# A change to a kernel

A Trainium2 kernel in Tile. Each change is traced through the code before it is run; then its result is given, and at the end why.

## The kernel

This version passes the check below. Parts that the changes do not touch are left out, as marked.

~~~python
from contextlib import ExitStack
import concourse.bass as bass
import concourse.tile as tile
from concourse import mybir
from concourse._compat import with_exitstack
F32 = mybir.dt.float32
F32R = mybir.dt.float32r
BF16 = mybir.dt.bfloat16
I8 = mybir.dt.int8
I32 = mybir.dt.int32
AF = mybir.ActivationFunctionType
ALU = mybir.AluOpType
AX = mybir.AxisListType
PSUM = bass.MemoryType.PSUM
P = 128
S = 4096
C = 256
NT = S // P
NB = S // 512
MASKED = -1e30
LN_EPS = 1e-5
V_N = 16 * 17 + 15
AHEAD = 4
HIGH = -4096
ROUND = 12582912.0
K_ID = 0
K_ONE = K_ID + P
K_RANK = K_ONE + 1
K_N = K_RANK + 8
C_QK = 0
C_KQ = C_QK + P
C_N = C_KQ + P
D_INC = 0
D_CH = D_INC + P
D_N = D_CH + 4
LEAD = 21
RATE = 48 / 60
KEPT = 9
A_N = 4 * 2 * 2 * 512
B_W = {3: 384, 2: 384, 1: 384, 0: 256}
B_AT = {3: A_N, 2: A_N + 4 * 384, 1: A_N + 8 * 384, 0: A_N + 12 * 384}
W_N = A_N + 12 * 384 + 4 * 256
def _constants():
    import numpy as np
    i = np.arange(P)
    a, b = i[:, None], i[None, :]
    chunk = (a // 32) == (b // 32)
    k = np.zeros((P, K_N), np.float32)
    k[:, K_ID : K_ID + P] = np.eye(P)
    k[:, K_ONE] = (i % 32) == 16
    k[:, K_RANK : K_RANK + 8] = 8 - np.arange(8)
    causal = np.zeros((P, C_N), np.float32)
    causal[:, C_QK : C_QK + P] = np.where(b > a, MASKED, 0.0)
    causal[:, C_KQ : C_KQ + P] = np.where(a > b, MASKED, 0.0)
    delta = np.zeros((P, D_N), np.float32)
    delta[:, D_INC : D_INC + P] = chunk & (a <= b)
    delta[:, D_CH : D_CH + 4] = ((i[:, None] // 32) == np.arange(4)[None, :]) / 32.0
    f = np.float32
    freq = f(1.0) / f(10000.0) ** (np.arange(0, 64, 2, dtype=f) / f(64))
    ang = np.arange(S, dtype=f)[:, None] * freq[None, :]
    trig = np.concatenate([np.cos(ang), np.sin(ang)], axis=1).astype(f)
    return {"const_k": k, "const_causal": causal, "const_delta": delta, "const_trig": trig}
def _straightest(low, high):
    path, n = [float(low[0])], len(low) - 1
    while len(path) <= n:
        x, y = len(path) - 1, path[-1]
        least, most, at_least, at_most = -1e9, 1e9, n, n
        for z in range(x + 1, n + 1):
            a, b = (low[z] - y) / (z - x), (high[z] - y) / (z - x)
            if a > most:
                at, slope = at_most, most
                break
            if b < least:
                at, slope = at_least, least
                break
            if a >= least:
                least, at_least = a, z
            if b <= most:
                most, at_most = b, z
        else:
            at, slope = at_least, max(least, 0.0)
        path += [y + slope * (w - x) for w in range(x + 1, at + 1)]
    return path
class _Net:
# ... lines 85 to 87 left out
    def t(self, pool, shape, tag, dt=F32, bufs=None):
        self.n += 1
        more = {} if bufs is None else {"bufs": bufs}
        return pool.tile(shape, dt, tag=tag, name=f"{tag}_{self.n}", **more)
# ... lines 92 to 107 left out
    def mm(self, out, lhsT, rhs, start=True, skip=False):
        self.tc.keep_in_program_order(
            self.nc.tensor.matmul(out, lhsT, rhs, start=start, stop=True, skip_group_check=skip)
        )
    def setup(self):
# ... lines 113 to 117 left out
        self.identb = self.t(cp, [P, P], "identb", BF16)
        nc.vector.tensor_copy(self.identb, self.ident)
        self.mhalf = self.t(cp, [P, 8], "mhalf")
        nc.vector.memset(self.mhalf, -0.5)
    def modulations(self, wp, pp):
        nc = self.nc
        wms, scbs = [], []
        for layer in range(2):
# ... lines 126 to 131 left out
            scbs.append(scb)
            rows = self.o[:, 12 * layer : 12 * layer + 12, :].rearrange("p n c -> p (n c)")
            wms.append(rows.rearrange("p (k n) -> p k n", k=2))
# ... lines 135 to 140 left out
        def made(layer, two):
# ... lines 142 to 145 left out
            for n, name in enumerate((("sa", "ca"), ("ga", "sb"), ("cb", "gb"))[two]):
# ... lines 147 to 151 left out
                own = self.o[:, 26, :].rearrange("p (k q) -> p k q", k=2)
                self.dv(
                    nc.vector.tensor_tensor(
                        own, row.rearrange("p (k q) -> p k q", q=P), eye.to_broadcast([P, 2, P]), ALU.mult
                    )
                )
                self.dv(nc.vector.tensor_reduce(col, own, AX.X, ALU.add))
# ... lines 159 to 166 left out
    def signed(self, m, name, row, layer):
# ... lines 168 to 170 left out
        self.dv(nc.vector.tensor_scalar(sign, g, 0.0, 2.0, ALU.is_ge, ALU.mult))
# ... lines 172 to 176 left out
    def attention(self):
# ... lines 178 to 180 left out
        self.kts = [[self.t((self.keys, ap_)[i], [P, S], f"kt{i}{p}", F32R) for p in range(2)] for i in range(2)]
        self.causal = self.t(ap_, [P, C_N], "causal", BF16)
        nc.gpsimd.dma_start(out=self.causal, in_=a["const_causal"])
        dp = self.ctx.enter_context(tc.tile_pool(name="halves", bufs=1, space=bass.MemoryType.DRAM))
        self.kd = self.t(dp, [3 * C, S], "kd")
        self.qd = self.t(dp, [3 * C, S], "qd")
        self.masks = []
        for at in (C_QK, C_KQ):
            self.masks.append(self.t(ap_, [P, 4, P], f"mask{at}", BF16))
        self.mxs = [self.t(ap_, [P, 4, 4, 2 + NB], f"mx{i}") for i in range(2)]
        for m in self.mxs:
            nc.gpsimd.memset(m, MASKED)
        steps = [(0, T) for T in range(4)]
        for g in range(3):
            steps += [(g, 7), (g + 1, 0), (g, 6), (g + 1, 1), (g, 5), (g, 4), (g + 1, 2), (g + 1, 3)]
        self.steps = steps + [(3, T) for T in (7, 6, 5, 4)]
        with ExitStack() as c:
            e = c.enter_context
            self.qp = e(tc.tile_pool(name="q", bufs=AHEAD))
            self.rowp = e(tc.tile_pool(name="rowp", bufs=2))
            self.ps_m = e(tc.tile_pool(name="ps_m", bufs=2, space=PSUM))
            self.order_maxima()
            self.attn_inputs()
            self.pexp = e(tc.tile_pool(name="pexp", bufs=10))
            self.small = e(tc.tile_pool(name="asmall", bufs=2))
            self.early = e(tc.tile_pool(name="early", bufs=2))
            self.ps_e = e(tc.tile_pool(name="ps_e", bufs=3, space=PSUM))
            self.ps_o = e(tc.tile_pool(name="ps_o", bufs=1, space=PSUM))
            self.interleave()
    def order_maxima(self):
        steps = self.steps
        self.halves_of = [2 * (4 * T + 3) for _, T in steps]
        order = []
        for k, n in enumerate(self.halves_of):
            order += [(k, False)] * 3 + ([(k - 1, True)] if k else []) + [(k, False)] * (n - 3)
        order.append((len(steps) - 1, True))
        self.order = order
        self.need = [order.index((k, True)) + 1 for k in range(len(steps))]
        self.first = [order.index((k, False)) for k in range(len(steps))] + [len(order)]
        self.streams, self.q, self.done = {}, {}, 0
    def ahead(self, upto):
        while self.done < upto:
            k, _ = self.order[self.done]
            if k not in self.streams:
                self.streams[k] = iter(self.maxima(*self.steps[k], k))
            next(self.streams[k])()
            self.done += 1
    def interleave(self):
        steps, need, first, order, ahead = self.steps, self.need, self.first, self.order, self.ahead
        start = [sum(self.halves_of[:k]) for k in range(len(steps) + 1)]
        last = {g: max(i for i, step in enumerate(steps) if step[0] == g) for g, _ in steps}
        low, high = [self.done] * (start[-1] + 1), [len(order)] * (start[-1] + 1)
        for k in range(len(steps)):
            for at in range(max(start[k] - 4, 0), len(low)):
                low[at] = max(low[at], need[k])
            for at in range(start[k], start[k + 1] + 1):
                loaded = k + AHEAD - (k > 0 and at < start[k] + 4)
                high[at] = min(high[at], first[min(loaded, len(steps))])
        pace = _straightest(low, [max(h, l) for h, l in zip(high, low)])
        self.load_keys(1)
        values, tail = None, None
        later, count = [], 0
        for i, (g, T) in enumerate(steps):
            if i and i + AHEAD - 1 < len(steps):
                self.load_queries(*steps[i + AHEAD - 1])
            for of, at in last.items():
                if at == i - 1 and of + 2 < 4:
                    self.load_keys(of + 2)
            ahead(need[i])
            if i == len(steps) - 4:
                self.mixture_vectors()
            if i == len(steps) - 2:
                later = self.mixture_early()
            for n, (logits, made) in enumerate(self.weighted(g, T)):
                for half in range(2):
                    logits[half]()
                    ahead(round(pace[start[i] + 2 * n + half + 1]))
                    if half and tail is not None:
                        tail()
                        tail = None
                    if values is not None:
                        tail = values(half) or tail
                values = made
                count += 1
                if later and count % 3 == 0:
                    later.pop(0)()
        for f in later:
            f()
        values(0)
        values(1)()
    def load_keys(self, g, b=None):
        cols = slice(0, S) if b is None else slice(512 * b, 512 * (b + 1))
        for h in range(4):
            pair, par = divmod(h, 2)
            r = 48 * (4 * g + h)
            self.nc.sync.dma_start(
                out=self.kts[g % 2][pair][64 * par : 64 * par + 48, cols].bitcast(F32),
                in_=self.kd[r : r + 48, cols],
            )
    def load_queries(self, g, T):
        cols = slice(512 * T, 512 * (T + 1))
        qs = [self.t(self.qp, [P, 512], f"q{pair}", F32R) for pair in range(2)]
        for h in range(4):
            pair, par = divmod(h, 2)
            r = 48 * (4 * g + h)
            self.nc.sync.dma_start(
                out=qs[pair][64 * par : 64 * par + 48, :].bitcast(F32), in_=self.qd[r : r + 48, cols]
            )
        self.q[g, T] = qs
    def attn_inputs(self):
        nc, tc, a = self.nc, self.tc, self.a
        gate = self.t(self.ctx_attn, [P, NT], "gate")
        with tc.tile_pool(name="aw", bufs=1) as wp, tc.tile_pool(name="ain", bufs=2) as ip, tc.tile_pool(
            name="aps", bufs=4, space=PSUM
        ) as pp:
            xs = a["L0_attn_x"].rearrange("o (n p) c -> p (o n) c", p=P)
            x4s, chains = {}, {}
            def load_block(b):
# ... lines 299 to 354 left out
            def block_moments(b):
                if b < NB:
                    chains[b] = moments(x4s[b], 4, "a")
            def block_applied(b):
                if b < NB:
                    applied(x4s[b], 4, *chains.pop(b), "a")
            def block(b):
# ... lines 362 to 382 left out
                def drift_by_channel():
                    pt = self.t(pp, [P, 512], "ps")
                    for s in range(4):
                        self.tp(pt[:, s * P : (s + 1) * P], more["hd"][:, s, :], self.ident)
                    more["gel"] = gel = self.t(ip, [P, 512], "gel")
                    nc.scalar.activation(gel, pt, AF.Gelu, bias=lnb, scale=lng)
                def drifted():
                    pd = self.t(pp, [16, 512], "ps")
                    self.mm(pd, w2b, more["gel"])
                    more["g16"] = g16 = self.t(ip, [16, 512], "g16", bufs=1)
                    nc.scalar.activation(g16, pd, AF.Gelu, bias=gbias, scale=gw1)
                def gates():
                    pg = self.t(pp, [P, 4], "ps")
                    for s in range(4):
                        self.mm(pg[:, s : s + 1], more["g16"][:, s * P : (s + 1) * P], gw2)
                    self.dv(nc.vector.tensor_copy(glog[:, 4 * b : 4 * b + 4], pg))
                def halves(dst, w, bias, scale, kinds, ch):
                    ps = self.t(pp, [P, 512], "ps")
                    for k in range(2):
                        self.mma(ps, w[:, k, ch * P : (ch + 1) * P], hT[:, k, :], k, 2)
                    full = self.t(ip, [P, 512], "full")
                    nc.scalar.activation(full, ps, AF.Identity, bias=bias[:, ch : ch + 1], scale=scale)
                    high = self.t(ip, [P, 512], "high")
                    self.dv(
                        nc.vector.tensor_scalar(high.bitcast(I32), full.bitcast(I32), HIGH, None, ALU.bitwise_and)
                    )
                    nc.gpsimd.tensor_tensor(full, full, high, ALU.subtract)
                    rows = dst[3 * P * ch : 3 * P * (ch + 1), cols].rearrange("(c i) n -> c i n", i=3)
                    for i, of in kinds:
                        nc.sync.dma_start(out=rows[:, i, :], in_=(high, full)[of])
                def keys(ch):
                    halves(self.kd, wk, bk, 1.0, ((0, 0), (1, 1), (2, 0)), ch)
                def queries(ch):
                    halves(self.qd, wq, bq, 0.25, ((0, 0), (1, 0), (2, 1)), ch)
                def weighed(s2):
                    ps = self.t(pp, [P, 2, C], "ps")
                    for s in range(2):
                        at = (2 * s2 + s) * P
                        for k in range(2):
                            self.mma(ps[:, s, :], hT[:, k, at : at + P], wv[:, k, :], k, 2)
                    for s in range(2):
                        self.dv(
                            nc.vector.tensor_tensor(
                                self.values(4 * b + 2 * s2 + s),
                                ps[:, s, :].rearrange("p (h d) -> p h d", d=16),
                                bv.rearrange("p (h d) -> p h d", d=16),
                                ALU.add,
                            )
                        )
                return [
                    [lambda: by_channel(0)],
                    [lambda: by_channel(1)],
                    [drift],
                    [lambda: keys(0), drift_applied],
                    [lambda: keys(1), lambda: self.load_keys(0, b)],
                    [drift_by_channel, lambda: block_moments(b + 1)],
                    [lambda: queries(0)],
                    [drifted, lambda: block_applied(b + 1)],
                    [lambda: queries(1), lambda: b < AHEAD and self.load_queries(*self.steps[b])],
                    [gates],
                    [lambda: weighed(0), lambda: b + 2 < NB and load_block(b + 2)],
                    [lambda: weighed(1)],
                ]
            self.dv(nc.vector.memset(self.kts[0][0].bitcast(F32), 1.0))
            block_moments(0)
            made(0, 0)
            block_applied(0)
            small_weights()
            for four, at in zip(self.masks, (C_QK, C_KQ)):
                self.dv(nc.scalar.copy(four, self.causal[:, at : at + P].unsqueeze(1).to_broadcast([P, 4, P])))
            self.dv(nc.gpsimd.memset(self.kts[0][1].bitcast(F32), 1.0))
            ones = self.vall[:, :, 0 : 16 * 17].rearrange("p n (h d) -> p n h d", d=17)[:, :, :, 16]
            nc.gpsimd.memset(ones, 1.0)
            nc.gpsimd.memset(self.vall[:, :, 16 * 17 :], 1.0)
            others = [lambda: made(0, 1), lambda: made(0, 2)] + [lambda t=t: made(1, t) for t in range(3)]
            slots, total = 12 * (NB - 1), self.first[AHEAD]
            for b in range(NB):
                if b == 1:
                    for kt in self.kts[1]:
                        self.dv(nc.gpsimd.memset(kt.bitcast(F32), 1.0))
                for n, parts in enumerate(block(b)):
                    for f in parts:
                        f()
                    if b == 0 and n >= 3 and others:
                        others.pop(0)()
                    due = total * max(12 * (b - 1) + n + 1, 0) // slots
                    self.ahead(min(due, self.first[min(max(b - (n < 4), 0), AHEAD)]))
            nc.scalar.activation(gate, glog, AF.Tanh, bias=gb2)
            for n in range(NT):
                v = self.values(n)
                nc.gpsimd.tensor_scalar(v, v, gate[:, n : n + 1], 1.0, ALU.mult, ALU.mult)
    def values(self, n):
        return self.vall[:, n, 0 : 16 * 17].rearrange("p (h d) -> p h d", d=17)[:, :, 0:16]
    def maxima(self, g, T, k):
        nc = self.nc
        kts, qs = self.kts[g % 2], self.q[g, T]
        mx = self.mxs[k % 2]
        pieces = []
        def add(pair, tiles, reduced, masked=False):
            ps = []
            def piece():
                ps.append(self.t(self.ps_m, [P, 2, 512], "m"))
                if masked:
                    for par in range(2):
                        self.mm(
                            ps[0][:, par, :], self.identb, self.masks[0].rearrange("p s k -> p (s k)"), skip=True
                        )
                for s, at, lo, w in tiles:
                    for par in range(2):
                        rows = slice(64 * par, 64 * par + 48)
                        self.mm(
                            ps[0][:, par, at : at + w],
                            qs[pair][rows, s * P : (s + 1) * P],
                            kts[pair][rows, lo : lo + w],
                            start=not masked,
                            skip=masked,
                        )
                reduced(ps[0])
            pieces.append(piece)
        def largest(pair, s, at, w, col):
            def reduced(ps):
                self.dv(
                    nc.vector.tensor_reduce(
                        mx[:, 2 * pair : 2 * pair + 2, s, col], ps[:, :, at : at + w], AX.X, ALU.max
                    )
                )
            return reduced
        def diagonal(pair):
            def reduced(ps):
                self.dv(
                    nc.vector.tensor_reduce(
                        mx[:, 2 * pair : 2 * pair + 2, :, 0],
                        ps.rearrange("p h (s k) -> p h s k", k=P),
                        AX.X,
                        ALU.max,
                    )
                )
            return reduced
        for pair in range(2):
            add(pair, [(s, P * s, 512 * T + P * s, P) for s in range(4)], diagonal(pair), masked=True)
            def both(ps, pair=pair):
                largest(pair, 1, 0, P, 1)(ps)
                largest(pair, 3, P, 3 * P, 1)(ps)
            add(pair, [(1, 0, 512 * T, P), (3, P, 512 * T, 3 * P)], both)
            add(pair, [(2, 0, 512 * T, 2 * P)], largest(pair, 2, 0, 2 * P, 1))
            for s in range(4):
                for ch in range(T):
                    add(pair, [(s, 0, 512 * ch, 512)], largest(pair, s, 0, 512, 2 + ch))
        pad = self.t(self.rowp, [P, 4, 2, 4], "pad")
        def halves():
            nm = self.t(self.rowp, [P, 4, 4], "nm")
            self.dv(nc.vector.tensor_reduce(nm, mx[:, :, :, 0 : 2 + T], AX.X, ALU.max, negate=True))
            hi = pad[:, :, 0, :]
            self.dv(nc.vector.tensor_scalar(hi.bitcast(I32), nm.bitcast(I32), HIGH, None, ALU.bitwise_and))
            self.dv(nc.vector.tensor_tensor(pad[:, :, 1, :], nm, hi, ALU.subtract))
        last = pieces[-1]
        pieces[-1] = lambda: (last(), halves())
        def queries():
            ps = self.t(self.ps_m, [P, 2, 512], "m")
            self.mm(ps[0:32, 0, 0:P], pad.rearrange("p h z s -> p (h z s)"), self.ident)
            rows = self.t(self.rowp, [32, P], "mrow")
            nc.scalar.copy(rows, ps[0:32, 0, 0:P])
            for h in range(4):
                pair, par = divmod(h, 2)
                at = slice(64 * par + 48, 64 * par + 50)
                nc.sync.dma_start(
                    out=qs[pair][at, :].bitcast(F32).rearrange("z (s q) -> z s q", s=4),
                    in_=rows[8 * h : 8 * h + 8, :],
                )
        pieces.append(queries)
        return pieces
    def weighted(self, g, T):
        nc = self.nc
        kts, qs = self.kts[g % 2], self.q.pop((g, T))
        po = self.t(self.ps_o, [P, 512], "o")
        units = [((j, 0, 512),) for j in range(4 * T)]
        units.append(tuple((4 * T + r, P * r, P) for r in range(4)))
        units.append(((4 * T, P, 384), (4 * T + 2, 384, P)))
        units.append(((4 * T + 1, 256, 256),))
        def times_values(n, es, half):
            parts, at = [], 0
            for j, lo, w in units[n]:
                parts.append((j, lo, w, at))
                at += w
            if len(parts) == 1:
                j, lo, w, at = parts[0]
                parts = [(j, lo, w // 2, at), (j, lo + w // 2, w // 2, at + w // 2)]
            some = parts[: len(parts) // 2] if half == 0 else parts[len(parts) // 2 :]
            for i, (j, lo, w, at) in enumerate(some):
                for h in range(4):
                    head = 17 * (4 * g + h)
                    self.mm(
                        po[32 * h : 32 * h + 32, lo : lo + w],
                        self.vall[:, j, head : head + 32],
                        es[h][:, at : at + w],
                        start=(n == 0 and i == 0 and half == 0),
                        skip=True,
                    )
            if half == 0 or n + 1 < len(units):
                return None
            ot = self.t(self.small, [P, 512], "ot")
            nc.scalar.copy(ot, po)
            return lambda: self.divided(g, T, ot)
        def logits(n, es, pair):
            masked = n == 4 * T
            pss = [self.t(self.ps_e, [P, 512], "e") for _ in range(2)]
            if masked:
                for ps in pss:
                    self.mm(ps, self.identb, self.masks[1].rearrange("p s k -> p (s k)"), skip=True)
            at = 0
            for j, lo, w in units[n]:
                for par, ps in enumerate(pss):
                    rows = slice(64 * par, 64 * par + 50)
                    self.mm(
                        ps[:, at : at + w],
                        kts[pair][rows, j * P : (j + 1) * P],
                        qs[pair][rows, lo : lo + w],
                        start=not masked,
                        skip=masked,
                    )
                at += w
            for ps in pss:
                e = self.t(self.pexp, [P, 512], "e")
                nc.scalar.activation(e[:, 0:at], ps[:, 0:at], AF.Exp)
                es.append(e)
        for n in range(len(units)):
            es = []
            yield (
                [lambda n=n, es=es, pair=pair: logits(n, es, pair) for pair in range(2)],
                lambda half, n=n, es=es: times_values(n, es, half),
            )
    def divided(self, g, T, ot):
        nc = self.nc
        ps = self.t(self.ps_m, [P, 2, 512], "m")
        pt = ps[:, 0, :].rearrange("p (s h d) -> p s h d", h=4, d=32)
        for s in range(4):
            self.tc.keep_in_program_order(
                nc.tensor.transpose(pt[:, s].rearrange("p h d -> p (h d)"), ot[:, s * P : (s + 1) * P], self.ident)
            )
        rec = self.t(self.small, [P, 4, 4], "rec")
        self.dv(nc.vector.reciprocal(rec, pt[:, :, :, 16]))
        self.dv(
            nc.vector.tensor_tensor(
                self.o[:, 4 * T : 4 * T + 4, 64 * g : 64 * (g + 1)].rearrange("p s (h d) -> p s h d", d=16),
                pt[:, :, :, 0:16],
                rec.unsqueeze(3).to_broadcast([P, 4, 4, 16]),
                ALU.mult,
            )
        )
    def mixture(self):
        nc, tc = self.nc, self.tc
        with ExitStack() as c:
            e = c.enter_context
            self.mw = e(tc.tile_pool(name="mw", bufs=1))
            self.ms = e(tc.tile_pool(name="ms", bufs=2))
            self.xp = e(tc.tile_pool(name="mx", bufs=3))
            self.pa = e(tc.tile_pool(name="mpa", bufs=4, space=PSUM))
            self.pb = e(tc.tile_pool(name="mpb", bufs=4, space=PSUM))
            self.xd = self.t(self.dram, [NB, P, 4, C], "xd")
            self.xs = {0: self.t(self.xp, [P, 4, C], "x")}
            self.load_x(1)
            self.w["2"] = [self.t(self.mw, [P, 2, 8, C], f"w2{k}", F32R) for k in range(2)]
            so = self.t(self.mw, [P, 2, C], "wso")
            nc.sync.dma_start(out=so, in_=self.w["so"])
            self.w["so"] = so
            for n, f in enumerate(self.before_experts(0)):
                f()
                if 9 <= n < 13:
                    for k in range(2):
                        self.split_expert(self.ms, k, 2 * (n - 9))
            taps, early = self.taps_in_weights(), []
            for b in range(NB):
                if b + 2 < NB:
                    self.load_x(b + 2)
                ahead = self.before_experts(b + 1) if b + 1 < NB else []
                slots = [0, 0, 1, 2, 3, 5, 7, 7, 9, 10, 10, 11, 12, 13, 14, 15, 16, 17]
                for n, f in enumerate(self.experts(b)):
                    f()
                    if early and n in (4, 8, 12, 16):
                        early.pop(0)()
                    while ahead and slots[-len(ahead)] <= n:
                        ahead.pop(0)()
                    if b and n in (12, 15, 18) and taps:
                        taps.pop(0)()
                nc.sync.dma_start(out=self.xd[b], in_=self.xs.pop(b))
                if b == NB - 2:
# ... lines 669 to 679 left out
                    fp = self.ctx.enter_context(tc.tile_pool(name="first", bufs=1, side="right"))
# ... lines 681 to 688 left out
    def taps_in_weights(self):
# ... lines 690 to 707 left out
        own = self.t(self.mw, [P, 2], "own")
        self.dv(nc.vector.tensor_tensor(own, fw[:, 0, :, 1], fw[:, 1, :, 1], ALU.add))
        for i in (2, 3):
            self.dv(nc.vector.tensor_tensor(own, own, fw[:, i, :, 1], ALU.add))
        self.dv(nc.vector.tensor_scalar(own, own, 2.0, None, ALU.add))
        pieces = []
        def kept(full, outs):
            _, n, width = full.shape
            cut = self.t(self.ms, [P, 512], "cut")[:, 0 : n * width].rearrange("p (n w) -> p n w", n=n)
            self.dv(nc.vector.tensor_scalar(cut.bitcast(I32), full.bitcast(I32), HIGH, None, ALU.bitwise_and))
            self.dv(nc.gpsimd.tensor_tensor(full, full, cut, ALU.subtract))
            for half, of in enumerate((cut, full)):
                for i in range(n):
                    nc.sync.dma_start(out=td[:, outs[half][i] : outs[half][i] + width], in_=of[:, i, :])
        def queries_keys(t, k):
# ... lines 723 to 726 left out
            kept(full, [[512 * (4 * t + 2 * half + k)] for half in range(2)])
        def values(t):
# ... lines 729 to 731 left out
            outs = [
                [B_AT[t] + B_W[t] * (2 * half + k) + (P if k == 0 and t else 0) for k in range(2)]
                for half in range(2)
            ]
            kept(full, outs)
        def mixer(t):
            full = self.t(self.ms, [P, 512], "full")[:, 0:C].rearrange("p (k n) -> p k n", k=2)
            for k in range(2):
                col = own[:, k : k + 1] if t == 3 else fw[:, 2 - t, k, 0:1]
                self.dv(nc.vector.tensor_scalar(full[:, k], self.ident, col, None, ALU.mult))
            kept(full, [[B_AT[t] + B_W[t] * (2 * half + k) + C * k for k in range(2)] for half in range(2)])
        for t in range(4):
            pieces += [lambda t=t, k=k: queries_keys(t, k) for k in range(2)]
            pieces.append(lambda t=t: values(t))
            if t:
                pieces.append(lambda t=t: mixer(t))
        return pieces
    def halves(self, full, high, low):
        nc = self.nc
        cut = self.t(self.ms, [P, 512], "cut")
        self.dv(nc.vector.tensor_scalar(cut.bitcast(I32), full.bitcast(I32), HIGH, None, ALU.bitwise_and))
        nc.scalar.copy(high, cut)
        self.dv(nc.gpsimd.tensor_tensor(low, full, cut, ALU.subtract))
    def mixture_vectors(self):
        nc, a, cp = self.nc, self.a, self.const
        m = self.mods[0]
        room = self.kts[0][1].bitcast(F32)
        wo, wso = (room[:, 512 * n : 512 * n + 512].rearrange("p (k n) -> p k n", k=2) for n in range(2))
        self.x0 = x0 = room[:, 1024:2048].rearrange("p (s n) -> p s n", s=4)
        bo = room[:, 2048:2304]
        self.w = {"o": wo, "so": wso, "bo": bo}
        self.w["g"] = self.weight(cp, a["L0_ffn_w_gate"], 8, "wg")
        self.w["gbias"] = self.rows(cp, a["L0_ffn_gate_bias"], 8, "gbias")
        def kept(to, src, shape, op, by):
            t = self.t(self.early, [P, 512], "full")
            flat = t[:, 0 : shape[0] * shape[1]]
            wide = flat.rearrange("p (k n) -> p k n", k=shape[0])
            nc.sync.dma_start(out=wide, in_=src)
            nc.gpsimd.tensor_tensor(wide, wide, by.unsqueeze(1).to_broadcast([P, *shape]), op)
            nc.sync.dma_start(out=to, in_=wide)
        kept(wo, a["L0_attn_Wo"].rearrange("(k p) n -> p k n", p=P), (2, C), ALU.mult, m["ga"])
        kept(wso, a["L0_ffn_w_shared_out"].rearrange("(k p) n -> p k n", p=P), (2, C), ALU.mult, m["gb"])
        kept(bo.unsqueeze(1), a["L0_attn_bo"].partition_broadcast(P).unsqueeze(1), (1, C), ALU.mult, m["ga"])
        xs = a["L0_attn_x"].rearrange("o (n p) c -> p (o n) c", p=P)
        for n in (0, 2):
            kept(x0[:, n : n + 2, :], xs[:, n : n + 2, :], (2, C), ALU.add, bo)
    def mixture_early(self):
        a, w = self.a, self.w
        w["in"] = [
            self.kts[0][0][:, 2048 * i : 2048 * (i + 1)].rearrange("p (h k n) -> p h k n", h=2, k=2)
            for i in range(2)
        ]
        pieces = []
        for i, name in enumerate(("L0_ffn_w_shared_in", "L0_ffn_w1_shared")):
            for k in range(2):
                src = a[name][k * P : (k + 1) * P, :]
                pieces.append(lambda i=i, k=k, src=src: self.split(src, w["in"][i][:, 0, k], w["in"][i][:, 1, k]))
        return pieces
    def split(self, src, high, low):
        nc = self.nc
        full = self.t(self.early, [P, 512], "full")
        nc.sync.dma_start(out=full, in_=src)
        cut = self.t(self.early, [P, 512], "cut")
        nc.vector.tensor_scalar(cut.bitcast(I32), full.bitcast(I32), HIGH, None, ALU.bitwise_and)
        nc.scalar.copy(high, cut)
        nc.gpsimd.tensor_tensor(low, full, cut, ALU.subtract)
    def split_expert(self, pool, k, e):
        nc, w = self.nc, self.w
        src = self.a["L0_ffn_w2"][e : e + 2, k * P : (k + 1) * P, :].rearrange("e p c -> p e c")
        full = self.t(pool, [P, 512], "full")
        nc.sync.dma_start(out=full.rearrange("p (e c) -> p e c", e=2), in_=src)
        gb2 = self.mods[0]["gb"].unsqueeze(1).to_broadcast([P, 2, C])
        wide = full.rearrange("p (e c) -> p e c", e=2)
        nc.vector.tensor_tensor(wide, wide, gb2, ALU.mult)
        cut = self.t(pool, [P, 512], "cut")
        nc.vector.tensor_scalar(cut.bitcast(I32), full.bitcast(I32), HIGH, None, ALU.bitwise_and)
        high, low = (w["2"][k][:, h, e : e + 2].rearrange("p e c -> p (e c)") for h in range(2))
        nc.scalar.copy(high, cut)
        self.dv(nc.gpsimd.tensor_tensor(low, full, cut, ALU.subtract))
    def before_experts(self, b):
        nc, sp, w, m = self.nc, self.ms, self.w, self.mods[0]
        x4 = self.xs[b]
        oT = self.t(sp, [P, 2, 512], "oT", bufs=1)
        hT = self.t(sp, [P, 2, 512], "hT", bufs=1)
        hs = self.t(sp, [P, 2, 2, 512], "hs", F32R)
        hid0 = self.t(sp, [P, 2, 512], "hid0")
        hid1 = self.t(sp, [P, 2, 2, 512], "hid1", F32R)
        wd = self.t(sp, [P, 4, 8], "wd")
        self.hidden = (hid0, hid1, wd) if b == 0 else self.hidden
        self.following = (hid0, hid1, wd)
        st = self.t(sp, [P, 4, 6], "st")
        mv = self.t(sp, [P, 4, 2], "mv")
        rs = self.t(sp, [P, 4], "rs")
        nm = self.t(sp, [P, 4], "nm")
        xn = self.t(sp, [P, 4, C], "xn", bufs=1)
        def biased(b):
            if b < NB:
                x4 = self.xs[b]
                bo = w["bo"].unsqueeze(1).to_broadcast([P, 4, C])
                self.dv(nc.gpsimd.tensor_tensor(x4, x4, bo, ALU.add))
        def attended(k):
            ps = self.t(self.pa, [P, 512], "a")
            for s in range(4):
                self.tp(ps[:, s * P : (s + 1) * P], self.o[:, 4 * b + s, k * P : (k + 1) * P], self.ident)
            nc.scalar.copy(oT[:, k, :], ps)
        def projected(half):
            ps = self.t(self.pa, [P, 2, C], "a")
            for s2 in range(2):
                s = 2 * half + s2
                for k in range(2):
                    self.mma(ps[:, s2, :], oT[:, k, s * P : (s + 1) * P], w["o"][:, k, :], k, 2)
            two = slice(2 * half, 2 * half + 2)
            old = x4 if b else self.x0
            self.dv(nc.vector.tensor_tensor(x4[:, two, :], ps, old[:, two, :], ALU.add))
            for s in (2 * half, 2 * half + 1):
                self.dv(nc.vector.bn_stats(st[:, s, :], x4[:, s, :]))
        def statistics():
            for s in range(4):
                self.dv(nc.vector.bn_aggr(mv[:, s, :], st[:, s, :]))
            ve = self.t(sp, [P, 4], "ve")
            self.dv(nc.vector.tensor_scalar(ve, mv[:, :, 1], LN_EPS, None, ALU.add))
            self.dv(nc.gpsimd.tensor_tensor(rs, ve, self.mhalf[:, 0:4], ALU.pow))
        def applied():
            self.dv(nc.vector.scalar_tensor_tensor(nm, mv[:, :, 0], -1.0, rs, ALU.mult, ALU.mult))
# ... lines 856 to 869 left out
        def gate():
# ... lines 871 to 882 left out
            nc.scalar.activation(ex, lg, AF.Exp)
            self.ex = ex
        def chosen():
# ... lines 886 to 893 left out
            for n in range(2):
# ... lines 895 to 899 left out
                first = self.t(sp, [P, 4], f"first{n}")
                self.dv(nc.vector.tensor_reduce(first, one, AX.X, ALU.max))
                self.dv(nc.vector.tensor_tensor(one, one, wide(first), ALU.is_equal))
# ... lines 903 to 926 left out
        pieces = [
# ... lines 928 to 935 left out
            gate,
            chosen,
        ]
        for i in range(2):
            for hc in range(2):
                for second in range(2):
                    pieces.append(lambda i=i, hc=hc, second=second: hidden(i, hc, second))
        return pieces
    def experts(self, b):
# ... lines 945 to 969 left out
        for s in range(4):
            x, rows = self.xs[b][:, s, :], slice(s * P, (s + 1) * P)
            pieces.append(lambda x=x, rows=rows: shared(x, rows))
            for ep in range(4):
                pieces.append(lambda x=x, rows=rows, s=s, ep=ep: pair(x, rows, s, ep))
# ... lines 975 to 1015 left out
    def stream(self, parts):
        waiting = []
        def later(n, f, quiet=False):
            waiting.append([n, f, quiet])
# ... lines 1020 to 1028 left out
        for at in parts(later):
# ... lines 1030 to 1033 left out
    def layer1_weights(self):
        nc, a, wp = self.nc, self.a, self.wp
        m = self.mods[1]
        w = self.w = {}
        w["masks"] = self.t(wp, [P, D_N], "masks")
        nc.sync.dma_start(out=w["masks"], in_=a["const_delta"])
# ... lines 1040 to 1066 left out
        for half in range(2):
            nc.sync.dma_start(
                out=onw[64 * half : 64 * half + 64, :],
# ... lines 1070 to 1080 left out
    def quantised_weight(self):
        nc, a, wp = self.nc, self.a, self.wp
# ... lines 1083 to 1087 left out
        for k in range(2):
            ps = self.t(self.pf, [P, C], "f", BF16)
            for ok in range(2):
                self.tp(ps[:, ok * P : (ok + 1) * P], wb[:, ok, k * P : (k + 1) * P], self.identb)
            self.dv(nc.vector.tensor_copy(self.w["qT"][:, k, :], ps))
    def fronts(self, later):
        nc = self.nc
        for b in range(NB):
# ... lines 1096 to 1099 left out
            for s in range(4):
                if s == 2 and b + 1 < NB:
# ... lines 1102 to 1143 left out
    def project(self, b, later):
        nc, w, m, sp = self.nc, self.w, self.mods[1], self.sp
        xn, hT, hh = self.xn, self.hT, self.hh
        for k in range(2):
# ... lines 1148 to 1153 left out
            cut = self.t(sp, [P, 512], "cut", bufs=1)
            self.dv(
                nc.vector.tensor_scalar(
                    cut.bitcast(I32), hT[:, k, 8:520].bitcast(I32), HIGH, None, ALU.bitwise_and
                )
            )
            nc.scalar.copy(hh[:, 0, k, 8:520], cut)
            nc.gpsimd.tensor_tensor(hh[:, 1, k, 8:520], hT[:, k, 8:520], cut, ALU.subtract)
# ... lines 1162 to 1177 left out
        for s in range(4):
            nc.gpsimd.tensor_tensor(
                gc[:, s],
                bg[:, s, 4:8].unsqueeze(2).to_broadcast([P, 4, 4]),
                w["masks"][:, D_CH : D_CH + 4].unsqueeze(1).to_broadcast([P, 4, 4]),
# ... lines 1183 to 1185 left out
        def gammas():
            pgm = self.t(self.pf, [P, 4, 2, 2, 4], "f")
            self.mm(pgm.rearrange("p s a b c -> p (s a b c)"), w["ones"], gc.rearrange("p s h c -> p (s h c)"))
            blk["gm"] = gm = self.t(sp, [P, 4, 2, 4], "gm", bufs=3)
            for par in range(2):
                half = slice(64 * par, 64 * par + 64)
                nc.scalar.copy(gm[half], pgm[half, :, :, par, :])
        later(4, gammas)
    def convolve(self, b, s, later):
# ... lines 1195 to 1200 left out
        def shifted(half, k, t):
            at = 8 + s * P - (3 - t)
            return self.hh[:, half, k, at : at + P]
        pqk = self.t(self.pf, [P, 2, C], "f")
        for t in range(4):
            for k in range(2):
                for wi, hi in halves:
                    at = 512 * (4 * t + 2 * wi + k)
                    self.mm(
# ... lines 1210 to 1213 left out
                        skip=True,
# ... lines 1215 to 1269 left out
        for t in (3, 2, 1, 0):
            for k in range(2):
                lo = P if k or not t else 0
                for wi, hi in halves:
                    at = B_AT[t] + B_W[t] * (2 * wi + k)
                    self.mm(
# ... lines 1276 to 1279 left out
                        skip=True,
                    )
                yield 0.5
        for i in range(2):
            for k in range(2):
                at = 8 + s * P - 4 * (i + 1)
                self.mm(
                    pvf[:, 3 * k, :], self.hT[:, k, at : at + P], w["far"][:, i, k, :], start=False, skip=True
# ... lines 1288 to 1294 left out
        nc.scalar.copy(two, pvf[:, 0:4:3, :])
# ... lines 1296 to 1304 left out
    def by_channel(self, n):
# ... lines 1306 to 1308 left out
        ps = self.t(self.pf, [P, 2, 2, P], "f")
# ... lines 1310 to 1316 left out
        nc.scalar.copy(qT, ps[:, 0])
        nc.scalar.copy(kT, ps[:, 1])
        kept.update(qT=qT, kT=kT)
    def products(self, n, later):
# ... lines 1321 to 1325 left out
        ps = [self.t(self.pf, [P, 2, P], "f") for _ in range(2)]
        for pair in range(2):
            for par in range(2):
                rows = slice(64 * par, 64 * par + 64)
                self.mm(ps[par][:, pair, :], kept["kT"][rows, pair, :], kept["kT"][rows, pair, :])
# ... lines 1331 to 1347 left out
    def solve(self, b, later):
        nc, sp, Ls = self.nc, self.sp, self.Ls
        T = self.t(sp, [P, 16, 32], "T", bufs=1)
        nc.gpsimd.memset(T, 0.0)
        for e in range(2):
            half = slice(64 * e, 64 * e + 64)
            nc.scalar.copy(
                T[half].rearrange("p m r -> p (m r)")[:, e : e + 34 * 15 + 1 : 34],
                Ls[half].rearrange("p i j -> p (i j)")[:, 33 * e : 33 * e + 66 * 15 + 1 : 66],
            )
        def column(j):
            m, n = j // 2 + 1, 31 - j
            step = self.t(sp, [P, 16, 32], "step", bufs=1)
            below = T[:, 0:m, j + 1 : 32]
            self.dv(
                nc.vector.tensor_tensor(
                    step[:, 0:m, 0:n],
                    T[:, 0:m, j].unsqueeze(2).to_broadcast([P, m, n]),
# ... lines 1366 to 1370 left out
        def last():
            column(30)
            dU = self.t(self.dp, [4, 4, 4, 32, 32], "dU")
            for e in range(2):
                nc.sync.dma_start(
                    out=dU.rearrange("t c h (m e) r -> (t c h) m e r", e=2)[:, :, e, :],
                    in_=T[64 * e : 64 * e + 64],
# ... lines 1378 to 1413 left out
    def from_inverse(self, n):
        nc, kept = self.nc, self.tiles[n]
        U = self.U[n % 6]
        ps = self.t(self.pf, [P, 4, P], "f")
        pu = ps[:, 0:2, :].rearrange("p a (b d) -> p (a b) d", d=64)
        for h in range(4):
            self.mm(pu[:, h, :], U[:, h, :], kept["v"][:, h, :])
        for h in range(4):
            pair, par = divmod(h, 2)
            self.mm(ps[64 * par : 64 * par + 64, 2 + pair, :], kept["kk"][:, h, :], U[:, h, :])
        uw = self.t(self.sp, [P, 4, P], "uw")
        nc.scalar.copy(uw, ps)
        kept["u"] = uw[:, 0:2, :].rearrange("p a (b d) -> p (a b) d", d=64)
        kept["w"] = uw[:, 2:4, :]
    def scan(self, n, later):
# ... lines 1429 to 1432 left out
        for c in range(4):
            rows = slice(32 * c, 32 * c + 32)
            state = self.state
            kept["states"].append(state)
            pw = self.t(self.pw, [P, 2, 512], "w")
            for pair in range(2):
                for par in range(2):
                    half = slice(64 * par, 64 * par + 64)
                    self.mm(pw[rows, par, 64 * pair : 64 * pair + 64], wT[half, pair, rows], state[half, pair, :])
# ... lines 1442 to 1460 left out
            for pair in range(2):
                for par in range(2):
                    h = 2 * pair + par
                    self.mm(
# ... lines 1465 to 1476 left out
    def weights(self, n):
        nc, kept = self.nc, self.tiles[n]
        ps = [self.t(self.pf, [P, 2, P], "f") for _ in range(2)]
        for pair in range(2):
            for par in range(2):
                rows = slice(64 * par, 64 * par + 64)
                self.mm(ps[par][:, pair, :], kept["kT"][rows, pair, :], kept["qT"][rows, pair, :])
        self.solving()
        kept["A"] = A = self.t(self.sp, [P, 4, P], "A")
        mask = self.w["masks"][:, D_INC : D_INC + P].unsqueeze(1).to_broadcast([P, 2, P])
        for par, ps in enumerate(ps):
# ... lines 1488 to 1490 left out
    def outputs(self, n):
        nc, sp, kept = self.nc, self.sp, self.tiles[n]
        po = self.t(self.pw, [P, 2, 512], "o")
        for c in range(4):
            rows = slice(32 * c, 32 * c + 32)
            for pair in range(2):
                for par in range(2):
                    half = slice(64 * par, 64 * par + 64)
                    self.tc.keep_in_program_order(
                        nc.tensor.matmul(
                            po[rows, par, 64 * pair : 64 * pair + 64],
                            kept["qT"][half, pair, rows],
                            kept["states"][c][half, pair, :],
# ... lines 1504 to 1508 left out
        for h in range(4):
            pair, par = divmod(h, 2)
            self.mm(
# ... lines 1512 to 1515 left out
                skip=True,
# ... lines 1517 to 1544 left out
    def outputs_by_channel(self, n):
        nc, kept = self.nc, self.tiles[n]
        ps = self.t(self.pf, [P, 2, P], "f")
# ... lines 1548 to 1550 left out
        nc.scalar.copy(oT, ps)
# ... lines 1552 to 1589 left out
    def rounded_by_channel(self, n):
        nc, kept = self.nc, self.tiles[n]
        ps = self.t(self.pf, [P, 2, P], "f", BF16)
        for k in range(2):
            self.tp(ps[:, k, :], kept["xq"][:, k * P : (k + 1) * P], self.identb)
        kept["xT"] = xT = self.t(self.sp, [P, 2, P], "xT", BF16)
        nc.scalar.copy(xT, ps)
# ... lines 1597 to 1645 left out
~~~

## The check

Each version is built for the chip and then run in the instruction-level simulator with its race detector on. The run must end, and the outputs must be finite and agree with the reference within bounds. A version can fail by a data race, a semaphore race, a deadlock, NaN or inf, wrong values, a read of memory that it has not written, or a refusal by the build. The simulator fills memory that was never written with NaN and refuses most reads of bytes that still belong to an earlier tile. Tile gives a tile its slot at its first write; tiles of one tag take their slots in the order in which the code first writes them, while other ready work may be reordered; a deadlock over slots is found when the kernel is built. The race detector takes semaphore waits and drains, with what follows from them, as order. Queue order serves between TensorE's matmuls and transposes, except in the row-tile case below; on another engine it does not order a compute instruction's write after an earlier compute instruction's read, whatever the distance. It also counts as data races, when nothing orders them, two engines on one PSUM bank and 32-partition quadrant, reads included; two matmuls from different row tiles of one tiling mode into one bank and quadrant; and two Pool instructions in which different Q7 cores both read or both write the same 16 partitions, the cores being counted from each operand's start partition. A wait on an engine's compute instruction covers its earlier compute instructions. Most reads of SBUF or PSUM bytes last written under another tensor's name are refused, padding included.

## Change 1, to the kernel above

~~~diff
--- before.py
+++ after.py
@@ -556,9 +556,10 @@
         kts, qs = self.kts[g % 2], self.q.pop((g, T))
         po = self.t(self.ps_o, [P, 512], "o")
         units = [((j, 0, 512),) for j in range(4 * T)]
-        units.append(tuple((4 * T + r, P * r, P) for r in range(4)))
-        units.append(((4 * T, P, 384), (4 * T + 2, 384, P)))
-        units.append(((4 * T + 1, 256, 256),))
+        own = [1, 2, 1]
+        units.append(((4 * T, 0, 512),))
+        units.append(((4 * T + 3, 384, P), (4 * T + 1, P, 384)))
+        units.append(((4 * T + 2, 256, 256),))
         def times_values(n, es, half):
             parts, at = [], 0
             for j, lo, w in units[n]:
@@ -567,7 +568,8 @@
             if len(parts) == 1:
                 j, lo, w, at = parts[0]
                 parts = [(j, lo, w // 2, at), (j, lo + w // 2, w // 2, at + w // 2)]
-            some = parts[: len(parts) // 2] if half == 0 else parts[len(parts) // 2 :]
+            first = (half == 0) == (n < 4 * T)
+            some = parts[: len(parts) // 2] if first else parts[len(parts) // 2 :]
             for i, (j, lo, w, at) in enumerate(some):
                 for h in range(4):
                     head = 17 * (4 * g + h)
@@ -584,11 +586,7 @@
             nc.scalar.copy(ot, po)
             return lambda: self.divided(g, T, ot)
         def logits(n, es, pair):
-            masked = n == 4 * T
             pss = [self.t(self.ps_e, [P, 512], "e") for _ in range(2)]
-            if masked:
-                for ps in pss:
-                    self.mm(ps, self.identb, self.masks[1].rearrange("p s k -> p (s k)"), skip=True)
             at = 0
             for j, lo, w in units[n]:
                 for par, ps in enumerate(pss):
@@ -597,13 +595,22 @@
                         ps[:, at : at + w],
                         kts[pair][rows, j * P : (j + 1) * P],
                         qs[pair][rows, lo : lo + w],
-                        start=not masked,
-                        skip=masked,
                     )
                 at += w
             for ps in pss:
                 e = self.t(self.pexp, [P, 512], "e")
                 nc.scalar.activation(e[:, 0:at], ps[:, 0:at], AF.Exp)
+                if n >= 4 * T:
+                    tri = e[:, 0 : P * own[n - 4 * T]].rearrange("p (s q) -> p s q", q=P)
+                    nc.gpsimd.affine_select(
+                        out=tri,
+                        in_=tri,
+                        pattern=[[0, own[n - 4 * T]], [1, P]],
+                        compare_op=ALU.is_ge,
+                        fill=0.0,
+                        base=0,
+                        channel_multiplier=-1,
+                    )
                 es.append(e)
         for n in range(len(units)):
             es = []
~~~

### Trace

1. Hunks in order.
 - Hunk 1 re-cuts the last three entries of `units` and adds `own = [1, 2, 1]`.
 - Hunk 2 changes which half of `parts` is taken: `first = (half == 0) == (n < 4 * T)`. It touches the matmuls into `po` (pool `ps_o`, one bank).
 - Hunk 3 drops the `identb` × `masks[1]` matmuls that opened each `"e"` PSUM tile of unit n = 4T (`ps_e`, 3 slots).
 - Hunk 4 drops `start=not masked, skip=masked`, so `mm` uses `start=True, skip=False`. It adds a Pool `affine_select`, in place on the first 128 or 256 columns of each `e` with n >= 4T (SBUF, `pexp`, 10 slots).

2. Coverage of (key block, query columns). The old set gave 4T→0:512, 4T+1→128:512, 4T+2→256:512 and 4T+3→384:512. The new entries are:
 - n=4T: `(4 * T, 0, 512)` gives 4T→0:512.
 - n=4T+1: `(4 * T + 3, 384, P), (4 * T + 1, P, 384)` gives 4T+3→384:512 at columns 0:128 and 4T+1→128:512 at columns 128:512.
 - n=4T+2: `(4 * T + 2, 256, 256)` gives 4T+2→256:512.

 The set is the same, with nothing doubled. Widths are 512, 512 and 256, each within one bank. The count stays 4T+3, so `halves_of = 2 * (4 * T + 3)` and `pace` still fit.

3. Does the triangle fall on the diagonal sub-block each time? The diagonal of 4T+r is at query columns 128r:128r+128.
 - n=4T, own 1: columns 0:128 are queries 0:128 against key block 4T, which is diagonal.
 - n=4T+1, own 2: columns 0:128 are queries 384:512 against 4T+3, diagonal. Columns 128:256 start at lo=128 against 4T+1, diagonal.
 - n=4T+2, own 1: columns 0:128 are queries 256:384 against 4T+2, diagonal.

 The remaining columns are wholly causal. `own[n - 4 * T]` has indices 0..2 only, under `if n >= 4 * T`.

4. Sign of the condition. Logits are laid out with key on partition and query on column, from `kts` as lhsT and `qs` as rhs. The old mask was `np.where(a > b, MASKED, 0.0)`, with a the partition. The new value is 0·s + 1·q − p, kept where ≥ 0. That keeps q ≥ p and fills p > q with 0. The diagonal element is kept in both. Pattern `[[0, own], [1, P]]` matches `tri` of shape [128, own, 128], the zero step restarting q for the second block. The result is the former exp(−1e30) = 0.

5. Written bits in the `"e"` PSUM tiles. For n=4T+1, par 0, the matmuls write ps[:,0:128] and ps[:,128:512], both with start. The Trainium skill's PSUM page says a starting matmul clears bits over the bank, not data. The second start therefore leaves the data of 0:128 standing, and nothing accumulates afterwards. The columns are disjoint and the Exp reads only `ps[:, 0:at]`. For n=4T+2, at=256, so the unwritten 256:512 is not read. The group check is now active, but each matmul is a complete group (`stop=True`).

6. Row tiles in one bank? Rows 0:50 go only to pss[0] and rows 64:114 only to pss[1], which are separate tiles and so separate banks. Removing the 128-row mask matmul leaves each tile written from one row-tile position. No collision between tiles arises here.

7. `po` start with swapped halves. T=0, n=0: n<0 is false. At half 0, `first` = (True == False) = False, so some = parts[1:] = (0, 256, 256, at 256), with i=0 and start=True for each of the four heads. Each head writes its own 32-partition quadrant, so each start clears its own quadrant's bits over the whole bank. At half 1, `first` = True, so parts[:1] = (0, 0, 256, at 0) with start=False; the bits are clear, so it overwrites. All 512 columns are then set. n=1, half 0: 4T+1 into 128:512 accumulates. Half 1: 4T+3 into 384:512 accumulates. n=2, half 0: `(2, 384, 128, at 128)`; half 1: `(2, 256, 128, at 0)`. Then `nc.scalar.copy(ot, po)` follows at half 1 of n=2, after every part.
 Middle trip, T=3, n=0: 0<12 gives `first` = True at half 0, start on columns 0:256; half 1 overwrites 256:512. n=12 takes the halves in reverse order, both accumulating. T=7, n=28..30 behaves alike.

8. Do the offsets `at` in times_values match those in logits? Both add w in `units[n]` order before `some` is chosen. For n=4T+1 they are 0 and 128 in both places. For a split single part the second starts at w//2. They match.

9. Who orders the new Pool access? The chain on one `e` tile is Exp (ScalarE) writes, affine_select (Pool) reads and writes, matmul (TensorE) reads. All go through the same tile, so the framework's access tracking gives each a semaphore wait. The matmuls into `po` are traced after both `logits` calls of that unit, since `values = made` is used in the next pass. A matmul reading only columns 256:512 at n=4T does not need the select; its own producer is the Exp. A slot's next Exp waits for all accessors of the old tile, Pool included.

10. Pool against Pool: `tri` covers 128 partitions from partition 0 for input and output, so each Q7 core touches its own 16. Neighbouring Pool work, such as `kept`'s and `split`'s tensor_tensor, also starts at partition 0. The `mx` memset and gate scaling do too. No cross-core overlap appears. Input and output are identical patterns of one instruction.

11. Operand legality. `e` is `self.pexp`, default F32, in SBUF. Pool is not given PSUM; the select follows the Exp out of PSUM. The following matmul takes `e` as plain F32, so no rounded-producer condition for F32R comes in. The Trainium skill does not say anything about affine_select itself; its arguments are an fp32 fill, an integer base and a multiplier of −1.

12. Could slots deadlock? Live `e` tiles: 4 of unit n−1 and 4 of unit n, 8 of 10, as before. `ps_e` allocates 2 of 3 per call, and their release depends on the Exp alone, not on Pool. Pool has late work waiting on DMAs, such as `kept` in `mixture_vectors`. That work needs `kts[0]` freed by group 2, whose last step precedes the final four. It does not need a select traced after it. `masks[1]` is still written by the scalar copy and now has no reader; this leaves no unwritten read.

13. Can the unmasked Exp overflow? The query rows carry −max over causal keys only, so a future key's logit may exceed it. Infinity needs a gap above about 88. The select replaces those values rather than multiplying, so a large finite value leaves no trace in the result. Queries are scaled by 0.25 over 16 channels of normalised input, so such a gap looks remote. The input and weight sizes are not printed, so this remains the residual doubt.

14. Weighing: coverage, triangle, bits, start order and slots all agree with the former arithmetic. The riskiest new access is the Pool in-place write to `e` between Exp and matmul, closed by `out=tri, in_=tri` being views of the tracked tile `e` that `es[h][:, at : at + w]` reads. Behind it come overflow in the unmasked triangle and an unseen rule on the select. The forecast is a pass.

Verdict before the run: it passes the check (chance of passing: 86 in 100).

### Result

The version produced NaN or inf.

~~~text
NonfiniteError: dt.float32@e_436_1913_set:[[512, 128], [1, 512]]_acted has 43 nonfinite elements, 0.06561279296875%
~~~

## Trying a fix

Step 13 left this open as its residual doubt: `e_436_1913` is a 128-by-512 `activation` output with 43 nonfinite elements, consistent with `Exp` overflowing on future keys. `affine_select` follows too late. A repair must bound diagonal logits before `Exp`, leaving causal ones alone.

~~~diff
--- before.py
+++ after.py
@@ -599,4 +599,7 @@
                 at += w
             for ps in pss:
+                if n >= 4 * T:
+                    block = ps[:, 0 : P * own[n - 4 * T]]
+                    self.dv(nc.vector.tensor_scalar(block, block, 60.0, None, ALU.min))
                 e = self.t(self.pexp, [P, 512], "e")
                 nc.scalar.activation(e[:, 0:at], ps[:, 0:at], AF.Exp)
~~~

Causal logits have their row maximum subtracted, so they lie near or below zero and a bound of 60 leaves them unchanged. Future keys give at most exp(60), finite in fp32, and the select then writes zero. The new VectorE access works in place on fp32 PSUM, between the matmuls and `Exp` on one tracked tile, and takes no new slot. A race or deadlock hidden by the early stop is the remaining risk, and looks small. Chance of passing: 87 in 100.

The patched version passed the check.

The run confirms that the clamp at 60.0 before `Exp` clears the refusal, and that no other fault the check looks for is left; the patched version was not run on a chip. This cures the fault. The mask matmuls stay out and the select stays in. The price is a VectorE pass on each diagonal piece between the matmuls and `Exp`. `masks[1]` is still filled, with no printed reader.

## Why change 1 failed

Deciding rule: a nonfinite activation output is refused, even where a later instruction would replace it. This comes from the message, which names an activation output; the check's text asks finiteness of the outputs. Before the change `MASKED` entered the sum ahead of `Exp`.

On a chip the Exp would meet the same too-large argument. Whether outputs suffer depends on `affine_select` replacing the value, as `fill=0.0` suggests; that is unsettled (not run).

The trace in hindsight. Step 13 reached the right place and weighed it wrongly: it called the gap "remote" from "16 channels of normalised input". That was assumed. Normalised input does not by itself bound the projected queries and keys, and no printed line bounds a future logit against the causal maximum. Query 0 of the sequence has a single causal key, so its maximum is one logit, which may be strongly negative, while 127 future keys of its block are exponentiated against it.

What the step said of the select erasing large values holds for finite ones, to which it was limited. An infinity is refused at the Exp output, before the select can replace it. Step 14 ranked the Pool write above the overflow as the main risk; the patched version keeps that write and passes.

The counts of units, offsets and starts in steps 2, 3, 7 and 8 hold.

To carry over. When a mask moves from before an exponential to after it, check that the subtracted maximum also covers the masked elements, or that something else, such as a clamp, bounds them before the exponential. If neither holds, the exponential can overflow in an intermediate, even though a later select would discard the value.
